# FFN stage rebalanced: last rounding step of the hidden quantiser moved to GPSIMD, ACT/PE/GPSIMD order reworked, earlier-pair max lead shortened, head-set loads moved later

A Trainium2 kernel in raw Bass, reviewed for correctness before it was run.

## The reference

~~~python
import numpy as np
import jax
import jax.numpy as jnp
def _softmax(x, axis=-1):
    return jax.nn.softmax(x, axis=axis)
def _gelu(x):
    return jax.nn.gelu(x, approximate=True)
def _silu(x):
    return jax.nn.silu(x)
def _sigmoid(x):
    return jax.nn.sigmoid(x)
def _layernorm(x, axis=-1, eps=1e-05):
    m = jnp.mean(x, axis=axis, keepdims=True)
    v = jnp.var(x, axis=axis, keepdims=True)
    return (x - m) / jnp.sqrt(v + eps)
def _scatter_add(tgt, idx, src, axis=0):
    return tgt.at[idx].add(src)
def _segment_sum(src, seg, n):
    return jax.ops.segment_sum(src, seg, n)
kernel_name = 'mk_macaron_d1_jaxref_r8_ccf4f0'
def setup_inputs(seed: int=0):
    np.random.seed(seed)
    _w = jnp.asarray
    def _L0_attn_setup():
        import jax, jax.numpy as jnp
        import numpy as np
        D_MODEL, D_K, D_V, H = (128, 64, 64, 16)
        B, N = (2, 256)
        key = jax.random.key(seed)
        ks = jax.random.split(key, 5)
        y = jax.random.normal(ks[0], (B, N, D_MODEL), dtype=jnp.float32)
        Wq = 0.001 * jax.random.normal(ks[1], (H * D_K, D_MODEL), dtype=jnp.float32)
        Wk = 0.001 * jax.random.normal(ks[2], (H * D_K, D_MODEL), dtype=jnp.float32)
        Wv = 0.001 * jax.random.normal(ks[3], (H * D_V, D_MODEL), dtype=jnp.float32)
        Wo = 0.001 * jax.random.normal(ks[4], (D_MODEL, H * D_V), dtype=jnp.float32)
        bq = jnp.zeros((H * D_K,), jnp.float32)
        bk = jnp.zeros((H * D_K,), jnp.float32)
        bv = jnp.zeros((H * D_V,), jnp.float32)
        bo = jnp.zeros((D_MODEL,), jnp.float32)
        return {'y': y, 'Wq': Wq, 'bq': bq, 'Wk': Wk, 'bk': bk, 'Wv': Wv, 'bv': bv, 'Wo': Wo, 'bo': bo}
    _L0_attn_in = _L0_attn_setup()
    def _L0_ffn_setup():
        import jax, jax.numpy as jnp
        import numpy as np
        BLOCK = 16
        _GRID = jnp.array([0.0, 0.5, 1.0, 1.5, 2.0, 3.0, 4.0, 6.0], dtype=jnp.float32)
        _MID = jnp.array([0.25, 0.75, 1.25, 1.75, 2.5, 3.5, 5.0], dtype=jnp.float32)
        def fp4_quant_dequant(x):
            shape = x.shape
            xb = x.reshape(shape[:-1] + (shape[-1] // BLOCK, BLOCK))
            scale = jnp.max(jnp.abs(xb), axis=-1, keepdims=True) / 6.0
            scale = jnp.maximum(scale, jnp.float32(1e-12))
            xn = xb / scale
            idx = jnp.searchsorted(_MID, jnp.abs(xn))
            q = _GRID[idx] * jnp.sign(xn) * scale
            return q.reshape(shape)
        def fp4_linear(x, w):
            xq = fp4_quant_dequant(x)
            wq = fp4_quant_dequant(w)
            return jnp.einsum('bsk,nk->bsn', xq, wq)
        key = jax.random.key(seed)
        k1, k2, k3, k4 = jax.random.split(key, 4)
        H, I = (128, 352)
        x = jax.random.normal(k1, (4, 512, H), dtype=jnp.float32)
        w_gate = jax.random.normal(k2, (I, H), dtype=jnp.float32) * 0.02
        w_up = jax.random.normal(k3, (I, H), dtype=jnp.float32) * 0.02
        w_down = jax.random.normal(k4, (H, I), dtype=jnp.float32) * 0.02
        return {'x': x, 'w_gate': w_gate, 'w_up': w_up, 'w_down': w_down}
    _L0_ffn_in = _L0_ffn_setup()
    _d = {'L0_attn_y': _L0_attn_in['y'], 'L0_attn_Wq': _L0_attn_in['Wq'], 'L0_attn_bq': _L0_attn_in['bq'], 'L0_attn_Wk': _L0_attn_in['Wk'], 'L0_attn_bk': _L0_attn_in['bk'], 'L0_attn_Wv': _L0_attn_in['Wv'], 'L0_attn_bv': _L0_attn_in['bv'], 'L0_attn_Wo': _L0_attn_in['Wo'], 'L0_attn_bo': _L0_attn_in['bo'], 'L0_ffn_w_gate': _L0_ffn_in['w_gate'], 'L0_ffn_w_up': _L0_ffn_in['w_up'], 'L0_ffn_w_down': _L0_ffn_in['w_down']}
    _x0 = _d['L0_attn_y']
    _d['L0_attn_y'] = jax.random.normal(jax.random.fold_in(jax.random.key(seed), 1), (1, 2048, 128), dtype=_x0.dtype)
    del _x0
    return _d
def reference(L0_attn_y, L0_attn_Wq, L0_attn_bq, L0_attn_Wk, L0_attn_bk, L0_attn_Wv, L0_attn_bv, L0_attn_Wo, L0_attn_bo, L0_ffn_w_gate, L0_ffn_w_up, L0_ffn_w_down):
    def _L0_attn_ref(y, Wq, bq, Wk, bk, Wv, bv, Wo, bo):
        import jax, jax.numpy as jnp
        import numpy as np
        D_MODEL, D_K, D_V, H = (128, 64, 64, 16)
        B, N = (2, 256)
        b_s, n, _ = y.shape
        scale = 1.0 / np.sqrt(D_K).astype(np.float32)
        q = (jnp.einsum('bnd,ed->bne', y, Wq) + bq).reshape(b_s, n, H, D_K).transpose(0, 2, 1, 3)
        k = (jnp.einsum('bnd,ed->bne', y, Wk) + bk).reshape(b_s, n, H, D_K).transpose(0, 2, 1, 3)
        v = (jnp.einsum('bnd,ed->bne', y, Wv) + bv).reshape(b_s, n, H, D_V).transpose(0, 2, 1, 3)
        att = jnp.einsum('bhqd,bhkd->bhqk', q, k) * scale
        att = jax.nn.softmax(att, axis=-1)
        out = jnp.einsum('bhqk,bhkd->bhqd', att, v)
        out = out.transpose(0, 2, 1, 3).reshape(b_s, n, H * D_V)
        out = jnp.einsum('bne,de->bnd', out, Wo) + bo
        return out
    def _L0_ffn_ref(x, w_gate, w_up, w_down):
        import jax, jax.numpy as jnp
        import numpy as np
        BLOCK = 16
        _GRID = jnp.array([0.0, 0.5, 1.0, 1.5, 2.0, 3.0, 4.0, 6.0], dtype=jnp.float32)
        _MID = jnp.array([0.25, 0.75, 1.25, 1.75, 2.5, 3.5, 5.0], dtype=jnp.float32)
        def fp4_quant_dequant(x):
            shape = x.shape
            xb = x.reshape(shape[:-1] + (shape[-1] // BLOCK, BLOCK))
            scale = jnp.max(jnp.abs(xb), axis=-1, keepdims=True) / 6.0
            scale = jnp.maximum(scale, jnp.float32(1e-12))
            xn = xb / scale
            idx = jnp.searchsorted(_MID, jnp.abs(xn))
            q = _GRID[idx] * jnp.sign(xn) * scale
            return q.reshape(shape)
        def fp4_linear(x, w):
            xq = fp4_quant_dequant(x)
            wq = fp4_quant_dequant(w)
            return jnp.einsum('bsk,nk->bsn', xq, wq)
        gate = fp4_linear(x, w_gate)
        y = fp4_linear(x, w_up)
        h = jax.nn.silu(gate) * y
        return fp4_linear(h, w_down)
    x = L0_attn_y
    x = x + 0.5 * _L0_ffn_ref(_layernorm(x, axis=-1), L0_ffn_w_gate, L0_ffn_w_up, L0_ffn_w_down)
    x = x + _L0_attn_ref(_layernorm(x, axis=-1), L0_attn_Wq, L0_attn_bq, L0_attn_Wk, L0_attn_bk, L0_attn_Wv, L0_attn_bv, L0_attn_Wo, L0_attn_bo)
    x = x + 0.5 * _L0_ffn_ref(_layernorm(x, axis=-1), L0_ffn_w_gate, L0_ffn_w_up, L0_ffn_w_down)
    return x
_drawn_inputs = setup_inputs
def setup_inputs(seed=0):
    import zlib
    import numpy as np
    out = dict(_drawn_inputs(seed))
    spreads = {'L0_attn_bq': (0.0, 2.0),
     'L0_attn_bk': (0.0, 2.0),
     'L0_attn_bv': (0.0, 0.8),
     'L0_attn_bo': (0.0, 0.1)}
    factors = {'L0_attn_Wq': 64.0,
     'L0_attn_Wk': 64.0,
     'L0_attn_Wv': 22.841,
     'L0_attn_Wo': 8.0,
     'L0_ffn_w_gate': 5.584,
     'L0_ffn_w_up': 5.323,
     'L0_ffn_w_down': 5.332}
    for name, (base, spread) in spreads.items():
        noise = np.random.default_rng([zlib.crc32(name.encode()), seed]).standard_normal(out[name].shape)
        drawn = base * np.exp(spread * noise) if base else spread * noise
        out[name] = jnp.asarray(drawn.astype(out[name].dtype))
    for name, factor in factors.items():
        out[name] = (out[name] * factor).astype(out[name].dtype)
    return out
~~~

## The kernel before

This version passed the check below.

Parts that the change does not touch are left out, as marked.

~~~python
from contextlib import ExitStack
import math
import concourse.bass as bass
from concourse import mybir
F32, F16, BF16, I32 = mybir.dt.float32, mybir.dt.float16, mybir.dt.bfloat16, mybir.dt.int32
ALU, ACT, AX = mybir.AluOpType, mybir.ActivationFunctionType, mybir.AxisListType
P = 128
N, D = 2048, 128
H, DK = 16, 64
E = H * DK
FF = 352
QB = 16
T = N // P
PAIRS = H // 2
FC = 3
FREM = FF - 2 * P
WS = 256.0
VW = 2 * DK + 1
QW = 512
UNITS = N // QW
STEPS = T // 2
HS = UNITS * STEPS
PS = 2 * HS
LEAD = 3
VLEAD = 2
NP = 5
RING = 4
KB4 = N // QW
MXH = T * KB4
OFF = 8
PRE = 2 * OFF
LNP = math.log(256.0)
PQ = 6 * P
OB = 4
MAGIC = 1.5 * 2.0 ** 22
EPS = 1e-5
CREDIT, DMA_CREDIT, OB_CREDIT = 2, 16, 4
def macaron_kernel(nc, y, wq_t, wk_t, wv_t, wo_t, bq, bk, bv, bo, w_gate, w_up, w_down, out):
    ctx = ExitStack()
    with ctx:
        def sb(name, shape, dt):
            return ctx.enter_context(nc.sbuf_tensor(name, shape, dt))
        def sem(name):
            return ctx.enter_context(nc.semaphore(name))
        def dram(name, shape, dt):
            return nc.dram_tensor(name, shape, dt).ap()
# ... lines 47 to 73 left out
        ARENA = 183000 // 4
# ... lines 75 to 86 left out
        OUT_AREA = T * E
# ... lines 88 to 91 left out
        C = area("o", 0)
        o_hi = C(T * E, F16).rearrange("p (t e) -> p t e", t=T)
        o_lo = C(T * E, F16).rearrange("p (t e) -> p t e", t=T)
        B = area("proj", 0)
# ... lines 96 to 103 left out
        C = area("att", OUT_AREA)
# ... lines 105 to 119 left out
        pl = pl_.rearrange("p (r c) -> p r c", r=RING)
        halves = lambda a: a.rearrange("p (a n) -> p a n", a=2)
        qa, ka = halves(qa), halves(ka)
        qb, kb = halves(qb), halves(kb)
        mq, mk = halves(mq), halves(mk)
        A = area("ffn", OUT_AREA)
        xn, t1, t2 = A(T * D), A(T * D), A(T * D)
        xs = A(2 * D)
        xs_hi, xs_lo = A(T * D, F16), A(T * D, F16)
        xt = A(4 * P, F16)
        sil = A(2 * FF)
        hbuf, hm, hq = A(2 * FF), A(2 * FF), A(2 * FF)
        hs_ = A(2 * FF)
        ht = A(2 * FC * P)
        hsc = A(3 * 2 * FF // QB)
        WALL = 2 * FC * P + FF
        wraw, wdq = A(WALL), A(WALL)
        ps = ctx.enter_context(nc.psum_tensor("ps", [P, 8, 512], F32))
        x_in, w_in, p_in, o_in = sem("x_in"), sem("w_in"), sem("p_in"), sem("o_in")
        ident_ready = sem("ident_ready")
        straight = sem("straight")
        sqrt_in, sqrt_out = sem("sqrt_in"), sem("sqrt_out")
        w_quant, w_turned, w_copied = sem("w_quant"), sem("w_turned"), sem("w_copied")
        gu_hi_done, gu_lo_done, bias_done, bias_added = (
            sem("gu_hi_done"), sem("gu_lo_done"), sem("bias_done"), sem("bias_added"))
        bv_spread = sem("bv_spread")
        x_biased, wo_split = sem("x_biased"), sem("wo_split")
        x_codes, pool_chain = sem("x_codes"), sem("pool_chain")
        xs_ready, x_turned, xt_ready = sem("xs_ready"), sem("x_turned"), sem("xt_ready")
        gu_done, sil_done, mul_done = sem("gu_done"), sem("sil_done"), sem("mul_done")
        h_chain, hq_ready, h_turned, ht_ready = sem("h_chain"), sem("hq_ready"), sem("h_turned"), sem("ht_ready")
        down_done, res_done = sem("down_done"), sem("res_done")
        xnt_done, xhi_done, xlo_done = sem("xnt_done"), sem("xhi_done"), sem("xlo_done")
        wsplit = sem("wsplit")
        ones_set = sem("ones_set")
        proj_done, qf_done = sem("proj_done"), sem("qf_done")
        qk_lo = [sem("q_lo_done"), sem("k_lo_done")]
        qk_hi = [sem("q_hi_done"), sem("k_hi_done")]
        qk_out = [[sem("q_out0"), sem("q_out1")], [sem("k_out0"), sem("k_out1")]]
        vproj_done, vf_done, vhi_done, vlo_done, mx_moved = (
            sem("vproj_done"), sem("vf_done"), sem("vhi_done"), sem("vlo_done"), sem("mx_moved"))
        v_out = [sem(f"v_out{s}") for s in range(4)]
        pads = sem("pads")
        set_in = [sem("set_in0"), sem("set_in1")]
        v_in = [sem("v_in0"), sem("v_in1")]
        m_in = [sem("m_in0"), sem("m_in1")]
        mrow_in = [sem("mrow_in0"), sem("mrow_in1")]
        scores, exps, split_v, split_p, pv = sem("scores"), sem("exps"), sem("split_v"), sem("split_p"), sem("pv")
        ring_full, ring_free = sem("ring_full"), sem("ring_free")
        mneg_ready = sem("mneg_ready")
        ocopy, post = sem("ocopy"), sem("post")
        o_turned, othi_done, otlo_done, oproj, y_added = (
            sem("o_turned"), sem("othi_done"), sem("otlo_done"), sem("oproj"), sem("y_added"))
        y_half = sem("y_half")
        out_sem = sem("out_sem")
        block = ctx.enter_context(nc.Block())
        x_rows = y.rearrange("o (t p) d -> p (o t) d", p=P)
        out_rows = out.rearrange("o (t p) d -> p (o t) d", p=P)
        xflat = x[:, :, :].rearrange("p t d -> p (t d)")
        HCH = 9
        def max_work(j):
            at = 2 * (j + OFF)
            par = 1 if at < MXH else (0 if at < 2 * MXH else 1)
            return [(par, (at + i) % MXH) for i in range(2)]
        def pool_share(s, last):
            return 4 * P if last and s >= HS - OFF else PQ
        TURN = (HS - OFF, PS - OFF)
        RING0 = MXH + 1 + PRE
        RINGP = 2 * MXH + 2
        @block.sync
        def _(sp):
            sp.dma_start(x[:, :, :], x_rows).then_inc(x_in, 16)
            for c in range(2):
                sp.dma_start(tiles(wraw[:, 0:3 * P], FC)[:, c, :], w_gate[c * P:(c + 1) * P, :]).then_inc(w_in, 16)
                sp.dma_start(tiles(wraw[:, 3 * P:6 * P], FC)[:, c, :], w_up[c * P:(c + 1) * P, :]).then_inc(w_in, 16)
            sp.dma_start(wraw[0:FREM, 2 * P:3 * P], w_gate[2 * P:FF, :]).then_inc(w_in, 16)
            sp.dma_start(wraw[0:FREM, 5 * P:6 * P], w_up[2 * P:FF, :]).then_inc(w_in, 16)
            sp.dma_start(wraw[:, 6 * P:WALL], w_down).then_inc(w_in, 16)
            for i, w in enumerate((wq_t, wk_t, wv_t)):
# ... lines 199 to 210 left out
            def load_m(row, a):
# ... lines 212 to 215 left out
                sp.dma_start(mk[DK:P, a, :], k_hi[r, :]).then_inc(m_in[a], 16)
            def load_set(row, a):
                r = bass.ds(row, DK)
                sp.dma_start(ka[0:DK, a, :], k_hi[r, :]).then_inc(set_in[a], 16)
# ... lines 220 to 227 left out
            def store_mrow(a):
                sp.dma_start(qb[DK:DK + 1, a, :].rearrange("o (t p) -> o t p", t=T), mrow[:, a, :]
                             ).then_inc(mrow_in[a], 16)
            store_qk(0, 0, slice(0, P))
            store_qk(1, 1, slice(P, 2 * P))
            for s in range(2):
                sp.wait_ge(qk_out[s][0], DMA_CREDIT + 32)
            load_m(0, 0)
            load_m(DK, 1)
            with sp.Fori(0, PAIRS // 2 - 1, 1) as i:
                for b in range(2):
                    store_qk(2 * i + 2 + b, b, bass.ds(2 * P * i + (2 + b) * P, P))
            for b in range(2):
                for s in range(2):
                    sp.wait_ge(qk_out[s][b], DMA_CREDIT + 32 * PAIRS // 2)
            sp.wait_ge(pads, 2)
            load_set(0, 0)
            load_set(DK, 1)
            with sp.Fori(0, T // 4, 1) as i:
                for s in range(4):
                    sp.wait_ge(vlo_done, CREDIT + 4 * i + s + 1)
                    sp.dma_start(v_all[:, bass.ds(4 * i + s, 1), :, :].rearrange("p o h c -> p (o h c)"),
                                 v_st[s]).then_inc(v_out[s], 16)
            for s in range(4):
                sp.wait_ge(v_out[s], DMA_CREDIT + 16 * T // 4)
            load_v(0, 0)
            load_v(1, 1)
            sp.wait_ge(ring_free, CREDIT + MXH + 1)
            store_mrow(0)
            with sp.Fori(0, PAIRS - 1, 1) as p:
                row = sp.snap(p * P + P)
                sp.wait_ge(ring_full, RING0 - PRE + RINGP * p)
                load_m(row, 0)
                sp.wait_ge(ring_free, CREDIT + RING0 + RINGP * p + MXH - PRE + 1)
                store_mrow(1)
                load_m(row + DK, 1)
                sp.wait_ge(scores, PS * p + HS)
                load_set(row, 0)
                sp.wait_ge(pv, CREDIT + PS * p + HS)
                load_v(2 * p + 2, 0)
                sp.wait_ge(ring_free, CREDIT + RING0 + RINGP * p + MXH - PRE + 1 + MXH + 1)
                store_mrow(0)
                sp.wait_ge(scores, PS * p + PS)
                load_set(row + DK, 1)
                sp.wait_ge(pv, CREDIT + PS * p + PS)
                load_v(2 * p + 3, 1)
            sp.wait_ge(ring_free, CREDIT + RING0 + RINGP * (PAIRS - 1) + MXH - PRE + 1)
            store_mrow(1)
            with sp.Fori(0, PAIRS, 1) as i:
                sp.wait_ge(res_done, CREDIT + PAIRS + i + 1)
                sp.dma_start(out_rows[:, bass.ds(2 * i, 2), :], x[:, bass.ds(2 * i, 2), :]).then_inc(out_sem, 16)
            sp.wait_ge(out_sem, 16 * PAIRS)
        @block.gpsimd
        def _(pool):
            for s in (down_done, ht_ready, res_done, *qk_lo, vf_done, qf_done, vlo_done, othi_done, otlo_done,
                      y_added, pv, post, ocopy, h_turned, hq_ready, h_chain, mx_moved,
                      ring_free):
                pool.sem_inc(s, CREDIT)
            pool.sem_inc(oproj, OB_CREDIT)
            for s in (*qk_out[0], *qk_out[1], *v_out):
                pool.sem_inc(s, DMA_CREDIT)
            nc.gpsimd.memset(ident[:, :], 0.0).then_inc(ident_ready, 1)
            pool.wait_ge(ident_ready, 1)
            nc.gpsimd.affine_select(out=ident[:, :], in_=ident[:, :], compare_op=ALU.not_equal, fill=1.0, base=0,
                                    pattern=[[-1, P]], channel_multiplier=1).then_inc(ident_ready, 1)
            pool.wait_ge(ident_ready, 2)
            nc.gpsimd.tensor_copy(ident16[:, :], ident[:, :]).then_inc(ident_ready, 1)
            pool.wait_ge(o_in, 16 * 3)
            nc.gpsimd.tensor_copy(bv_wide[:, :, :], bv_col[:, :].unsqueeze(2).broadcast_to([P, PAIRS, P])
                                  ).then_inc(bv_spread, 1)
            def ffn(k):
                XB = 2 * D // QB
                for i in range(PAIRS):
                    pool.wait_ge(x_codes, 2 * k + min(i, 1) + 1)
                    n = 3 * (PAIRS * k + i)
                    cols = slice(i * 2 * D, (i + 1) * 2 * D)
                    blocks = lambda a: a.rearrange("p (b c) -> p b c", c=QB)
                    scale = qscale[:, i * XB:(i + 1) * XB].unsqueeze(2).broadcast_to([P, XB, QB])
                    nc.gpsimd.tensor_tensor(blocks(xs_hi[:, cols]), blocks(t1[:, cols]), scale, ALU.mult
                                            ).then_inc(pool_chain, 1)
                    pool.wait_ge(pool_chain, n + 1)
                    nc.gpsimd.tensor_tensor(blocks(xs), blocks(t1[:, cols]), scale, ALU.mult
                                            ).then_inc(pool_chain, 1)
                    pool.wait_ge(pool_chain, n + 2)
                    nc.gpsimd.tensor_tensor(xs_lo[:, cols], xs, xs_hi[:, cols], ALU.subtract
                                            ).then_inc(pool_chain, 1)
                    pool.wait_ge(pool_chain, n + 3)
                HB = 2 * FF // QB
                with pool.Fori(0, PAIRS, 1) as i:
                    g = PAIRS * k + i
                    pool.wait_ge(h_turned, CREDIT + g)
                    pool.wait_ge(h_chain, CREDIT + (g + 1) * HCH)
                    nc.gpsimd.tensor_tensor(hs_.rearrange("p (b c) -> p b c", c=QB),
                                            hq.rearrange("p (b c) -> p b c", c=QB),
                                            hsc[:, HB:2 * HB].unsqueeze(2).broadcast_to([P, HB, QB]), ALU.mult
                                            ).then_inc(hq_ready, 1)
            ffn(0)
            pool.wait_ge(p_in, 16 * 5)
            nc.gpsimd.tensor_scalar(wf, wf, WS, 1.0, ALU.mult, ALU.mult).then_inc(wsplit, 1)
            pool.wait_ge(wsplit, 1)
            nc.gpsimd.tensor_copy(w_hi, wf).then_inc(wsplit, 1)
            pool.wait_ge(wsplit, 2)
            nc.gpsimd.tensor_tensor(w_lo, wf, w_hi, ALU.subtract).then_inc(wsplit, 1)
            pool.wait_ge(bias_added, 1)
            nc.gpsimd.tensor_tensor(x[:, :, :], x[:, :, :], bo_all[:, :].unsqueeze(1).broadcast_to([P, T, D]), ALU.add
                                    ).then_inc(x_biased, 1)
            nc.gpsimd.tensor_scalar(wo_sb[:, :, :], wo_sb[:, :, :], WS, 1.0, ALU.mult, ALU.mult).then_inc(wo_split, 1)
            pool.wait_ge(wo_split, 1)
            nc.gpsimd.tensor_copy(wo2[:, :, 0:D], wo_sb[:, :, :]).then_inc(wo_split, 1)
            pool.wait_ge(wo_split, 2)
            nc.gpsimd.tensor_tensor(wo2[:, :, D:2 * D], wo_sb[:, :, :], wo2[:, :, 0:D], ALU.subtract
                                    ).then_inc(wo_split, 1)
            with pool.Fori(0, PAIRS // 2, 1) as i:
                for b in range(2):
                    pool.wait_ge(qk_hi[1], 2 * i + b + 1)
                    nc.gpsimd.tensor_tensor(s_lo[1][b], qf[1][b], s_hi[1][b], ALU.subtract).then_inc(qk_lo[1], 1)
            with pool.Fori(0, T // 4, 1) as i:
                for s in range(4):
                    pool.wait_ge(vhi_done, 4 * i + s + 1)
                    v3 = v_st[s].rearrange("p (h c) -> p h c", h=H)
                    nc.gpsimd.tensor_tensor(v3[:, :, 0:DK], vf[s % 2].rearrange("p (h c) -> p h c", h=H),
                                            v3[:, :, DK:2 * DK], ALU.subtract).then_inc(vlo_done, 1)
            def split(s, p, last=False):
                r, n = s % RING, pool_share(s, last)
                pool.wait_ge(exps, PS * p + s + 1)
                nc.gpsimd.tensor_tensor(pl[:, r, 0:n], pf[:, r, 0:n], pf[:, r, 0:n].bitcast(BF16)[:, 1::2],
                                        ALU.subtract).then_inc(split_p, 1)
            for s in range(LEAD):
                split(s, 0)
# ... lines 357 to 363 left out
        def _(act):
# ... lines 365 to 367 left out
            def copy_x(g):
                act.wait_ge(x_turned, g + 1)
                act.wait_ge(gu_done, g)
                nc.scalar.activation(xt, ps[:, 0, :], ACT.Copy).then_inc(xt_ready, 1)
            def silu(g):
                act.wait_ge(gu_done, g + 1)
                act.wait_ge(mul_done, g)
                nc.scalar.activation(tiles(sil, 2), ps[:, 1:5:2, 0:FF], ACT.Silu, scale=1.0 / WS).then_inc(sil_done, 1)
            def copy_h(g):
                act.wait_ge(h_turned, CREDIT + g + 1)
                act.wait_ge(down_done, CREDIT + g)
                h4 = ht.rearrange("p (t c) -> p t c", t=2)
                nc.scalar.activation(h4[:, :, 0:2 * P], ps[:, 5:7, 0:2 * P], ACT.Copy).then_inc(ht_ready, 1)
                nc.scalar.activation(h4[0:FREM, :, 2 * P:3 * P], ps[0:FREM, 5:7, 2 * P:3 * P],
                                     ACT.Copy).then_inc(ht_ready, 1)
            def ffn(k):
                g0 = PAIRS * k
                copy_x(g0)
                silu(g0)
                copy_x(g0 + 1)
                silu(g0 + 1)
                copy_x(g0 + 2)
                with act.Fori(0, PAIRS - 3, 1) as i:
                    copy_h(g0 + i)
                    silu(g0 + i + 2)
                    copy_x(g0 + i + 3)
                for i in range(PAIRS - 3, PAIRS):
                    copy_h(g0 + i)
                    if i + 2 < PAIRS:
                        silu(g0 + i + 2)
            square_root(0)
            act.wait_ge(w_turned, 1)
            nc.scalar.activation(gu_hi[:, :, :], ps[:, 0:2, 0:FF], ACT.Copy, scale=WS).then_inc(gu_hi_done, 1)
            nc.scalar.activation(wd_t[:, 0:2, :], tiles(ps[:, 2, 0:2 * P], 2), ACT.Copy).then_inc(w_copied, 1)
            nc.scalar.activation(wd_t[0:FREM, 2, :], ps[0:FREM, 2, 2 * P:3 * P], ACT.Copy).then_inc(w_copied, 1)
            ffn(0)
            square_root(1)
            for c in range(4):
                act.wait_ge(xnt_done, c + 1)
                nc.scalar.activation(xt_hi[:, c * QW:(c + 1) * QW], ps[:, c, :], ACT.Copy).then_inc(xhi_done, 1)
            with act.Fori(0, PAIRS // 2, 1) as i:
                for b in range(2):
                    for s in range(2):
                        act.wait_ge(proj_done, 4 * i + 2 * b + s + 1)
                        act.wait_ge(qk_lo[s], CREDIT + 2 * i + b - s)
                        nc.scalar.activation(qf[s][b].rearrange("p (b c) -> p b c", b=4),
                                             ps[:, 4 * s:4 * s + 4, :], ACT.Identity, scale=1.0 / WS,
                                             bias=bqk[:, bass.ds(s * PAIRS + 2 * i + b, 1)]).then_inc(qf_done, 1)
            for s in range(2):
                act.wait_ge(qk_lo[s], CREDIT + PAIRS)
            act.wait_ge(ones_set, 4)
            with act.Fori(0, T // 4, 1) as i:
                for s in range(4):
# ... lines 421 to 423 left out
                    nc.scalar.activation(vf[b].rearrange("p (b c) -> p b c", b=2), ps[:, 2 * b:2 * b + 2, :],
                                         ACT.Copy, scale=1.0 / WS).then_inc(vf_done, 1)
                    act.wait_ge(v_out[s], DMA_CREDIT + 16 * i)
                    act.wait_ge(vf_done, CREDIT + 4 * i + s + 1)
                    nc.scalar.activation(v_st[s].rearrange("p (h c) -> p h c", h=H)[:, :, DK:2 * DK],
                                         vf[b].rearrange("p (h c) -> p h c", h=H), ACT.Copy).then_inc(vhi_done, 1)
            def exp(s, p):
                g = PS * p + s
                act.wait_ge(scores, g + 1)
                if s >= RING:
                    act.wait_ge(pv, CREDIT + g - RING + 1)
                elif not (isinstance(p, int) and p == 0):
                    act.wait_ge(pv, CREDIT + PS * p + s - RING + 1)
                nc.scalar.activation(pf[:, s % RING, :].rearrange("p (b c) -> p b c", b=2),
                                     ps[:, 2 * (s % 2):2 * (s % 2) + 2, :], ACT.Exp, scale=DK ** -0.5,
                                     bias=lnp_col[:, 0:1]).then_inc(exps, 1)
            def copy_o(u, p):
                act.wait_ge(pv, CREDIT + PS * p + (u + 1) * STEPS)
                if isinstance(p, int) and p == 0 and u == 0:
                    pass
                else:
                    act.wait_ge(post, CREDIT + NP * (2 * UNITS * p + u))
                nc.scalar.activation(oc.rearrange("p (b c) -> p b c", b=2), ps[:, 4:6, 0:2 * VW],
                                     ACT.Copy).then_inc(ocopy, 1)
            act.wait_ge(pads, 2)
            for s in range(LEAD):
                exp(s, 0)
# ... lines 451 to 468 left out
        def _(dve):
# ... lines 470 to 480 left out
            def norm(k, dst):
# ... lines 482 to 484 left out
                dve.wait_ge(straight, done[0])
                var, root, inv, quo, both, rstd = (ln_s[:, i, :] for i in range(6))
                nc.vector.tensor_scalar(var, mv[:, :, 1], EPS, None, ALU.add).then_inc(sqrt_in, 1)
                dve.wait_ge(sqrt_out, k + 1)
                link(nc.vector.reciprocal(inv, root))
                link(nc.vector.tensor_tensor(quo, var, inv, ALU.mult))
                link(nc.vector.tensor_tensor(both, quo, root, ALU.add))
                link(nc.vector.tensor_scalar(both, both, 0.5, None, ALU.mult))
                link(nc.vector.reciprocal(rstd, both))
                for t in range(T):
                    loose(nc.vector.tensor_scalar(dst[:, t * D:(t + 1) * D], x[:, t, :], mv[:, t, 0:1],
                                                  rstd[:, t:t + 1], ALU.subtract, ALU.mult))
                dve.wait_ge(straight, done[0])
            def quantise(chain, src, codes, m, inv, scale, am, n):
                blocks = lambda a: a[:, 0:n].rearrange("p (b c) -> p b c", c=QB)
                nb = n // QB
                wide = lambda a: a[:, 0:nb].unsqueeze(2).broadcast_to([P, nb, QB])
                chain(nc.vector.tensor_reduce(am[:, 0:nb], blocks(src), AX.X, ALU.max, apply_absolute_value=True))
                chain(nc.vector.tensor_scalar(scale[:, 0:nb], am[:, 0:nb], 1.0 / 6.0, 1e-12, ALU.mult, ALU.max))
                chain(nc.vector.reciprocal(inv[:, 0:nb], scale[:, 0:nb]))
                chain(nc.vector.tensor_scalar(inv[:, 0:nb], inv[:, 0:nb], 1.0 - 2.0 ** -22, None, ALU.mult))
                chain(nc.vector.tensor_tensor(blocks(codes), blocks(src), wide(inv), ALU.mult))
                chain(nc.vector.tensor_scalar(m[:, 0:n].bitcast(I32), codes[:, 0:n].bitcast(I32), 0x7F800000, None,
                                              ALU.bitwise_and))
                chain(nc.vector.tensor_scalar(m[:, 0:n], m[:, 0:n], 1.0, MAGIC, ALU.max, ALU.mult))
                chain(nc.vector.tensor_tensor(codes[:, 0:n], codes[:, 0:n], m[:, 0:n], ALU.add))
                chain(nc.vector.tensor_tensor(codes[:, 0:n], codes[:, 0:n], m[:, 0:n], ALU.subtract))
            def wide(a, nb):
                return a.unsqueeze(2).broadcast_to([P, nb, QB])
            HB = 2 * FF // QB
            def gate(g):
                dve.wait_ge(sil_done, g + 1)
                dve.wait_ge(h_chain, CREDIT + g * HCH)
                nc.vector.scalar_tensor_tensor(out=tiles(hbuf, 2), in0=ps[:, 2:5:2, 0:FF], scalar=1.0 / WS,
                                               in1=tiles(sil, 2), op0=ALU.mult, op1=ALU.mult
                                               ).then_inc(mul_done, 1)
            def quant_h(g):
                n = [0]
                def chain(ins):
                    n[0] += 1
                    ins.then_inc(h_chain, 1)
                    dve.wait_ge(h_chain, CREDIT + g * HCH + n[0])
                    if n[0] == 1:
                        dve.wait_ge(hq_ready, CREDIT + g)
                dve.wait_ge(mul_done, g + 1)
                am, sc, iv = (hsc[:, i * HB:(i + 1) * HB] for i in range(3))
                quantise(chain, hbuf, hq, hm, iv, sc, am, 2 * FF)
                assert n[0] == HCH
            def residual(g, i):
                dve.wait_ge(down_done, CREDIT + g + 1)
                xx = x[:, bass.ds(2 * i, 2), :]
                nc.vector.scalar_tensor_tensor(out=xx, in0=tiles(ps[:, 7, 0:2 * D], 2), scalar=0.5, in1=xx,
                                               op0=ALU.mult, op1=ALU.add).then_inc(res_done, 1)
            def ffn(k):
                xb = 2 * D // QB
                quantise(link, xn, t1, t2, qinv, qscale, amax, 2 * D)
                dve.sem_inc(x_codes, 1)
                if k == 0:
                    split_weights()
                quantise(link, xn[:, 2 * D:], t1[:, 2 * D:], t2, qinv[:, xb:], qscale[:, xb:], amax[:, xb:],
                         (T - 2) * D)
                dve.sem_inc(x_codes, 1)
                g0 = PAIRS * k
                for i in range(2):
# ... lines 549 to 555 left out
                residual(g0 + PAIRS - 1, PAIRS - 1)
            nc.vector.memset(lnp_col[:, :], LNP).then_inc(pads, 1)
            dve.wait_ge(x_in, 16)
            norm_stats(range(T))
# ... lines 560 to 565 left out
            nc.vector.tensor_tensor(wdq.rearrange("p (b c) -> p b c", c=QB),
                                    t1[:, 0:WALL].rearrange("p (b c) -> p b c", c=QB),
                                    wide(qscale[:, 0:nb], nb), ALU.mult).then_inc(w_quant, 1)
            dve.wait_ge(w_quant, 1)
            def split_weights():
# ... lines 571 to 581 left out
            for c in range(4):
                dve.wait_ge(xhi_done, c + 1)
                nc.vector.tensor_tensor(xt_lo[:, c * QW:(c + 1) * QW], ps[:, c, :],
                                        xt_hi[:, c * QW:(c + 1) * QW], ALU.subtract).then_inc(xlo_done, 1)
            dve.wait_ge(bias_done, 1)
            nc.vector.tensor_tensor(bo_all[:, :], bo_row[:, :], ps[:, 7, 0:D], ALU.add).then_inc(bias_added, 1)
            link(nc.vector.memset(kb[DK:P, :, :], 0.0))
            loose(nc.vector.memset(kb[DK:DK + 1, :, :], 1.0))
            link(nc.vector.memset(qb[DK:P, :, :], 0.0))
            nc.vector.memset(rs, 0.0).then_inc(pads, 1)
            with dve.Fori(0, PAIRS // 2, 1) as i:
                for b in range(2):
# ... lines 594 to 608 left out
            def row_of_max(par, ring, p, n):
                at = RING0 + RINGP * p + ring if p is not None else ring
                dve.wait_ge(ring_free, CREDIT + at)
                nc.vector.tensor_reduce(mneg[:, par, :], mx[:, par, :].rearrange("p (q k) -> p q k", k=KB4),
                                        AX.X, ALU.max, negate=True).then_inc(mneg_ready, 1)
                dve.wait_ge(ring_full, at + 1)
                nc.vector.tensor_copy(mrow[:, par, :], ps[0:T, 6 + ring_slot(ring, p), 0:P]).then_inc(ring_free, 1)
            def split(s, p, last=False):
                r, n = s % RING, pool_share(s, last)
                dve.wait_ge(exps, PS * p + s + 1)
                nc.vector.tensor_tensor(pl[:, r, n:2 * QW], pf[:, r, n:2 * QW],
                                        pf[:, r, n:2 * QW].bitcast(BF16)[:, 1::2],
                                        ALU.subtract).then_inc(split_v, 1)
            def normalise(u, part, p):
                g = 2 * UNITS * p + u
# ... lines 624 to 628 left out
                if part == 0:
                    dve.wait_ge(ocopy, CREDIT + g + 1)
                    nc.vector.reciprocal(rs, o4[:, :, 2 * DK]).then_inc(post, 1)
                    return
                if part > 1:
                    dve.wait_ge(post, CREDIT + NP * g + part)
                if part == 1:
                    nc.vector.tensor_tensor(o3, o4[:, :, 0:DK], o4[:, :, DK:2 * DK], ALU.add).then_inc(post, 1)
                elif part == 2:
                    nc.vector.tensor_tensor(n3, o3, rs.unsqueeze(2).broadcast_to([P, 4, DK]), ALU.mult
                                            ).then_inc(post, 1)
                elif part == 3:
                    nc.vector.tensor_copy(o_hi[here], n3).then_inc(post, 1)
                else:
                    nc.vector.tensor_tensor(o_lo[here], n3, o_hi[here], ALU.subtract).then_inc(post, 1)
            with dve.Fori(0, T // 4, 1) as i:
                dve.wait_ge(mx_moved, CREDIT + i)
                for m in range(4 * KB4):
                    dve.wait_ge(ring_full, 4 * KB4 * i + m + 1)
# ... lines 648 to 650 left out
                nc.vector.tensor_scalar(mx[:, 0, bass.ds(4 * KB4 * i, 4 * KB4)], mx16[:, :], 1.0, None, ALU.mult
                                        ).then_inc(mx_moved, 1)
            dve.wait_ge(mx_moved, CREDIT + T // 4)
            row_of_max(0, MXH, None, 0)
            for m in range(PRE):
# ... lines 656 to 680 left out
            def join(b):
                dve.wait_ge(oproj, OB_CREDIT + PAIRS * (b + 1))
                dve.wait_ge(x_biased, 1)
                for h in range(2):
# ... lines 685 to 688 left out
                    nc.vector.scalar_tensor_tensor(out=xx, in0=o[:, :, h * D:(h + 1) * D], scalar=1.0 / WS, in1=xx,
                                                   op0=ALU.mult, op1=ALU.add
                                                   ).then_inc(y_added if h else y_half, 1)
                dve.wait_ge(y_added, CREDIT + b + 1)
                norm_stats(range(4 * b, 4 * b + 4))
            for b in range(UNITS):
# ... lines 695 to 706 left out
        def _(pe):
# ... lines 708 to 719 left out
            def turn_x(g, i):
                pe.wait_ge(pool_chain, 3 * (g + 1))
                pe.wait_ge(xt_ready, g)
                for h, part in enumerate((xs_hi, xs_lo)):
# ... lines 724 to 727 left out
                last.then_inc(x_turned, 1)
            def gate_up(g):
                pe.wait_ge(xt_ready, g + 1)
                pe.wait_ge(mul_done, g)
# ... lines 732 to 738 left out
                last.then_inc(gu_done, 1)
            def turn_h(g):
                pe.wait_ge(hq_ready, CREDIT + g + 1)
                pe.wait_ge(ht_ready, CREDIT + 2 * g)
                for t in range(2):
                    for c in range(FC):
                        r = P if c < 2 else FREM
                        last = nc.tensor.transpose(ps[0:r, 5 + t, c * P:(c + 1) * P],
                                                   hs_[:, t * FF + c * P:t * FF + c * P + r], ident[:, :])
                last.then_inc(h_turned, 1)
            def down(g):
                pe.wait_ge(ht_ready, CREDIT + 2 * (g + 1))
# ... lines 751 to 754 left out
                        last = nc.tensor.matmul(ps[:, 7, t * D:(t + 1) * D],
                                                ht[0:r, (t * FC + c) * P:(t * FC + c + 1) * P], wd_t[0:r, c, :],
                                                start=(c == 0), stop=(c == FC - 1))
                last.then_inc(down_done, 1)
            def ffn(k):
                g0 = PAIRS * k
                turn_x(g0, 0)
                gate_up(g0)
                turn_x(g0 + 1, 1)
                gate_up(g0 + 1)
                turn_x(g0 + 2, 2)
                with pe.Fori(0, PAIRS - 3, 1) as i:
                    turn_h(g0 + i)
                    gate_up(g0 + i + 2)
                    turn_x(g0 + i + 3, i + 3)
                    down(g0 + i)
                for i in range(PAIRS - 3, PAIRS):
                    turn_h(g0 + i)
                    if i + 2 < PAIRS:
                        gate_up(g0 + i + 2)
                    down(g0 + i)
            pe.wait_ge(w_copied, 2)
            pe.wait_ge(gu_lo_done, 1)
            ffn(0)
            pe.wait_ge(res_done, CREDIT + PAIRS)
            pe.wait_ge(ones_set, 1)
            for c in range(4):
                for t in range(4):
                    last = nc.tensor.transpose(ps[:, c, t * P:(t + 1) * P],
                                               xn_b[:, (4 * c + t) * D:(4 * c + t + 1) * D], ident[:, :])
                last.then_inc(xnt_done, 1)
            pe.wait_ge(o_in, 16 * 3)
            pe.wait_ge(bv_spread, 1)
# ... lines 788 to 807 left out
            with pe.Fori(0, T // 4, 1) as i:
                for s in range(4):
                    pe.wait_ge(vf_done, CREDIT + 4 * i + s - 1)
                    tok = bass.ds(i * 4 * P + s * P, P)
                    for c in range(2):
                        o = ps[:, 2 * (s % 2) + c, :]
                        w = slice(2 * E + c * QW, 2 * E + (c + 1) * QW)
                        for n, (a, b) in enumerate(((xt_hi, w_hi), (xt_hi, w_lo), (xt_lo, w_hi))):
# ... lines 816 to 818 left out
                            if n != 1:
                                m = 2 * c + n // 2
                                pe.wait_ge(ring_free, CREDIT + 4 * KB4 * i + KB4 * s + m - 1)
                                nc.tensor.matmul(ps[:, 6 + m % 2, :], mq[:, 0, tok], mk[:, 0, m * QW:(m + 1) * QW],
                                                 start=True, stop=True).then_inc(ring_full, 1)
            pe.wait_ge(vlo_done, CREDIT + T)
            def slot(ring, p):
# ... lines 826 to 856 left out
            def weigh(j, i, p):
                a, k, r = j // HS, j % STEPS, j % RING
                g = PS * p + j
                if i == 0:
# ... lines 861 to 864 left out
                  if k == 0 and not (isinstance(p, int) and p == 0 and j == 0):
                    pe.wait_ge(ocopy, CREDIT + 2 * UNITS * p + j // STEPS)
                for q in range(4):
                    cols = slice(i * QW + q * P, i * QW + (q + 1) * P)
# ... lines 869 to 875 left out
                if i == 1:
                    last.then_inc(pv, 1)
            turn_max(0, MXH, None, 0)
            pe.wait_ge(m_in[1], 64)
# ... lines 880 to 905 left out
            pair(PAIRS - 1, True)
            pe.wait_ge(post, CREDIT + NP * 2 * UNITS * PAIRS)
            pe.wait_ge(ocopy, CREDIT + 2 * UNITS * PAIRS)
            pe.wait_ge(wo_split, 3)
            with pe.Fori(0, UNITS // 2, 1) as i:
# ... lines 911 to 921 left out
                for n in range(2 * PAIRS):
# ... lines 923 to 927 left out
                    if c == 0:
                        pe.wait_ge(y_added, CREDIT + 2 * i + b - 1)
                    for t in range(4):
                        o = ps[:, 4 + 2 * b + t // 2, (t % 2) * 2 * D:(t % 2 + 1) * 2 * D]
# ... lines 932 to 938 left out
_INS = ["y", "wq_t", "wk_t", "wv_t", "wo_t", "bq", "bk", "bv", "bo", "w_gate", "w_up", "w_down"]
def kernel(L0_attn_y, L0_attn_Wq, L0_attn_bq, L0_attn_Wk, L0_attn_bk, L0_attn_Wv, L0_attn_bv, L0_attn_Wo,
# ... lines 941 to 953 left out
    args = [nc.dram_tensor(f"in_{n}", arrays[n].shape, mybir.dt.from_np(arrays[n].dtype), kind="ExternalInput").ap()
            for n in _INS]
    out = nc.dram_tensor("out_0", (1, N, D), F32, kind="ExternalOutput").ap()
# ... lines 957 to 960 left out
~~~

## The change

The FFN loop should run with less waiting. The vector engine drops the final subtraction of the hidden quantiser, and GPSIMD takes codes and scales into its own buffers `hd` and `hsc2`, so the vector engine can start the next pair before the dequantised tile has been transposed. GPSIMD interleaves the x and h dequantisation, while PE and ACT put the gate/up work ahead of the transpose work. In attention, the row-max lead shrinks from 8 steps to 6, and the first head-set loads move behind the V stores.

~~~diff
--- before.py
+++ after.py
@@ -26,9 +26,9 @@
 NP = 5
 RING = 4
 KB4 = N // QW
 MXH = T * KB4
-OFF = 8
+OFF = 6
 PRE = 2 * OFF
 LNP = math.log(256.0)
 PQ = 6 * P
 OB = 4
@@ -131,8 +131,9 @@
         hbuf, hm, hq = A(2 * FF), A(2 * FF), A(2 * FF)
         hs_ = A(2 * FF)
         ht = A(2 * FC * P)
         hsc = A(3 * 2 * FF // QB)
+        hsc2, hd = A(2 * FF // QB), A(2 * FF)
         WALL = 2 * FC * P + FF
         wraw, wdq = A(WALL), A(WALL)
         ps = ctx.enter_context(nc.psum_tensor("ps", [P, 8, 512], F32))
         x_in, w_in, p_in, o_in = sem("x_in"), sem("w_in"), sem("p_in"), sem("o_in")
@@ -143,8 +144,9 @@
         gu_hi_done, gu_lo_done, bias_done, bias_added = (
             sem("gu_hi_done"), sem("gu_lo_done"), sem("bias_done"), sem("bias_added"))
         bv_spread = sem("bv_spread")
         x_biased, wo_split = sem("x_biased"), sem("wo_split")
+        h_taken = sem("h_taken")
         x_codes, pool_chain = sem("x_codes"), sem("pool_chain")
         xs_ready, x_turned, xt_ready = sem("xs_ready"), sem("x_turned"), sem("xt_ready")
         gu_done, sil_done, mul_done = sem("gu_done"), sem("sil_done"), sem("mul_done")
         h_chain, hq_ready, h_turned, ht_ready = sem("h_chain"), sem("hq_ready"), sem("h_turned"), sem("ht_ready")
@@ -175,9 +177,9 @@
         block = ctx.enter_context(nc.Block())
         x_rows = y.rearrange("o (t p) d -> p (o t) d", p=P)
         out_rows = out.rearrange("o (t p) d -> p (o t) d", p=P)
         xflat = x[:, :, :].rearrange("p t d -> p (t d)")
-        HCH = 9
+        HCH = 8
         def max_work(j):
             at = 2 * (j + OFF)
             par = 1 if at < MXH else (0 if at < 2 * MXH else 1)
             return [(par, (at + i) % MXH) for i in range(2)]
@@ -239,16 +241,16 @@
                     store_qk(2 * i + 2 + b, b, bass.ds(2 * P * i + (2 + b) * P, P))
             for b in range(2):
                 for s in range(2):
                     sp.wait_ge(qk_out[s][b], DMA_CREDIT + 32 * PAIRS // 2)
-            sp.wait_ge(pads, 2)
-            load_set(0, 0)
-            load_set(DK, 1)
             with sp.Fori(0, T // 4, 1) as i:
                 for s in range(4):
                     sp.wait_ge(vlo_done, CREDIT + 4 * i + s + 1)
                     sp.dma_start(v_all[:, bass.ds(4 * i + s, 1), :, :].rearrange("p o h c -> p (o h c)"),
                                  v_st[s]).then_inc(v_out[s], 16)
+            sp.wait_ge(pads, 2)
+            load_set(0, 0)
+            load_set(DK, 1)
             for s in range(4):
                 sp.wait_ge(v_out[s], DMA_CREDIT + 16 * T // 4)
             load_v(0, 0)
             load_v(1, 1)
@@ -279,9 +281,9 @@
             sp.wait_ge(out_sem, 16 * PAIRS)
         @block.gpsimd
         def _(pool):
             for s in (down_done, ht_ready, res_done, *qk_lo, vf_done, qf_done, vlo_done, othi_done, otlo_done,
-                      y_added, pv, post, ocopy, h_turned, hq_ready, h_chain, mx_moved,
+                      y_added, pv, post, ocopy, h_turned, h_taken, hq_ready, h_chain, mx_moved,
                       ring_free):
                 pool.sem_inc(s, CREDIT)
             pool.sem_inc(oproj, OB_CREDIT)
             for s in (*qk_out[0], *qk_out[1], *v_out):
@@ -294,34 +296,42 @@
             nc.gpsimd.tensor_copy(ident16[:, :], ident[:, :]).then_inc(ident_ready, 1)
             pool.wait_ge(o_in, 16 * 3)
             nc.gpsimd.tensor_copy(bv_wide[:, :, :], bv_col[:, :].unsqueeze(2).broadcast_to([P, PAIRS, P])
                                   ).then_inc(bv_spread, 1)
+            def dequant_x(k, i):
+                XB = 2 * D // QB
+                n = 3 * (PAIRS * k + i)
+                cols = slice(i * 2 * D, (i + 1) * 2 * D)
+                blocks = lambda a: a.rearrange("p (b c) -> p b c", c=QB)
+                scale = qscale[:, i * XB:(i + 1) * XB].unsqueeze(2).broadcast_to([P, XB, QB])
+                pool.wait_ge(x_codes, 2 * k + min(i, 1) + 1)
+                nc.gpsimd.tensor_tensor(blocks(xs_hi[:, cols]), blocks(t1[:, cols]), scale, ALU.mult
+                                        ).then_inc(pool_chain, 1)
+                pool.wait_ge(pool_chain, n + 1)
+                nc.gpsimd.tensor_tensor(blocks(xs), blocks(t1[:, cols]), scale, ALU.mult
+                                        ).then_inc(pool_chain, 1)
+                pool.wait_ge(pool_chain, n + 2)
+                nc.gpsimd.tensor_tensor(xs_lo[:, cols], xs, xs_hi[:, cols], ALU.subtract
+                                        ).then_inc(pool_chain, 1)
+                pool.wait_ge(pool_chain, n + 3)
+            def dequant_h(g):
+                HB = 2 * FF // QB
+                pool.wait_ge(h_chain, CREDIT + (g + 1) * HCH)
+                nc.gpsimd.tensor_copy(hsc2, hsc[:, HB:2 * HB]).then_inc(h_taken, 1)
+                nc.gpsimd.tensor_tensor(hd, hq, hm, ALU.subtract).then_inc(h_taken, 1)
+                pool.wait_ge(h_turned, CREDIT + g)
+                pool.wait_ge(h_taken, CREDIT + 2 * (g + 1))
+                nc.gpsimd.tensor_tensor(hs_.rearrange("p (b c) -> p b c", c=QB),
+                                        hd.rearrange("p (b c) -> p b c", c=QB),
+                                        hsc2.unsqueeze(2).broadcast_to([P, HB, QB]), ALU.mult
+                                        ).then_inc(hq_ready, 1)
             def ffn(k):
-                XB = 2 * D // QB
+                for i in range(3):
+                    dequant_x(k, i)
                 for i in range(PAIRS):
-                    pool.wait_ge(x_codes, 2 * k + min(i, 1) + 1)
-                    n = 3 * (PAIRS * k + i)
-                    cols = slice(i * 2 * D, (i + 1) * 2 * D)
-                    blocks = lambda a: a.rearrange("p (b c) -> p b c", c=QB)
-                    scale = qscale[:, i * XB:(i + 1) * XB].unsqueeze(2).broadcast_to([P, XB, QB])
-                    nc.gpsimd.tensor_tensor(blocks(xs_hi[:, cols]), blocks(t1[:, cols]), scale, ALU.mult
-                                            ).then_inc(pool_chain, 1)
-                    pool.wait_ge(pool_chain, n + 1)
-                    nc.gpsimd.tensor_tensor(blocks(xs), blocks(t1[:, cols]), scale, ALU.mult
-                                            ).then_inc(pool_chain, 1)
-                    pool.wait_ge(pool_chain, n + 2)
-                    nc.gpsimd.tensor_tensor(xs_lo[:, cols], xs, xs_hi[:, cols], ALU.subtract
-                                            ).then_inc(pool_chain, 1)
-                    pool.wait_ge(pool_chain, n + 3)
-                HB = 2 * FF // QB
-                with pool.Fori(0, PAIRS, 1) as i:
-                    g = PAIRS * k + i
-                    pool.wait_ge(h_turned, CREDIT + g)
-                    pool.wait_ge(h_chain, CREDIT + (g + 1) * HCH)
-                    nc.gpsimd.tensor_tensor(hs_.rearrange("p (b c) -> p b c", c=QB),
-                                            hq.rearrange("p (b c) -> p b c", c=QB),
-                                            hsc[:, HB:2 * HB].unsqueeze(2).broadcast_to([P, HB, QB]), ALU.mult
-                                            ).then_inc(hq_ready, 1)
+                    dequant_h(PAIRS * k + i)
+                    if i + 3 < PAIRS:
+                        dequant_x(k, i + 3)
             ffn(0)
             pool.wait_ge(p_in, 16 * 5)
             nc.gpsimd.tensor_scalar(wf, wf, WS, 1.0, ALU.mult, ALU.mult).then_inc(wsplit, 1)
             pool.wait_ge(wsplit, 1)
@@ -387,15 +397,15 @@
                 copy_x(g0 + 1)
                 silu(g0 + 1)
                 copy_x(g0 + 2)
                 with act.Fori(0, PAIRS - 3, 1) as i:
+                    silu(g0 + i + 2)
                     copy_h(g0 + i)
-                    silu(g0 + i + 2)
                     copy_x(g0 + i + 3)
                 for i in range(PAIRS - 3, PAIRS):
-                    copy_h(g0 + i)
                     if i + 2 < PAIRS:
                         silu(g0 + i + 2)
+                    copy_h(g0 + i)
             square_root(0)
             act.wait_ge(w_turned, 1)
             nc.scalar.activation(gu_hi[:, :, :], ps[:, 0:2, 0:FF], ACT.Copy, scale=WS).then_inc(gu_hi_done, 1)
             nc.scalar.activation(wd_t[:, 0:2, :], tiles(ps[:, 2, 0:2 * P], 2), ACT.Copy).then_inc(w_copied, 1)
@@ -494,9 +504,9 @@
                 for t in range(T):
                     loose(nc.vector.tensor_scalar(dst[:, t * D:(t + 1) * D], x[:, t, :], mv[:, t, 0:1],
                                                   rstd[:, t:t + 1], ALU.subtract, ALU.mult))
                 dve.wait_ge(straight, done[0])
-            def quantise(chain, src, codes, m, inv, scale, am, n):
+            def quantise(chain, src, codes, m, inv, scale, am, n, whole=True):
                 blocks = lambda a: a[:, 0:n].rearrange("p (b c) -> p b c", c=QB)
                 nb = n // QB
                 wide = lambda a: a[:, 0:nb].unsqueeze(2).broadcast_to([P, nb, QB])
                 chain(nc.vector.tensor_reduce(am[:, 0:nb], blocks(src), AX.X, ALU.max, apply_absolute_value=True))
@@ -507,9 +517,10 @@
                 chain(nc.vector.tensor_scalar(m[:, 0:n].bitcast(I32), codes[:, 0:n].bitcast(I32), 0x7F800000, None,
                                               ALU.bitwise_and))
                 chain(nc.vector.tensor_scalar(m[:, 0:n], m[:, 0:n], 1.0, MAGIC, ALU.max, ALU.mult))
                 chain(nc.vector.tensor_tensor(codes[:, 0:n], codes[:, 0:n], m[:, 0:n], ALU.add))
-                chain(nc.vector.tensor_tensor(codes[:, 0:n], codes[:, 0:n], m[:, 0:n], ALU.subtract))
+                if whole:
+                    chain(nc.vector.tensor_tensor(codes[:, 0:n], codes[:, 0:n], m[:, 0:n], ALU.subtract))
             def wide(a, nb):
                 return a.unsqueeze(2).broadcast_to([P, nb, QB])
             HB = 2 * FF // QB
             def gate(g):
@@ -523,13 +534,13 @@
                 def chain(ins):
                     n[0] += 1
                     ins.then_inc(h_chain, 1)
                     dve.wait_ge(h_chain, CREDIT + g * HCH + n[0])
-                    if n[0] == 1:
-                        dve.wait_ge(hq_ready, CREDIT + g)
+                    if n[0] in (1, 4):
+                        dve.wait_ge(h_taken, CREDIT + 2 * g - 1 + n[0] // 4)
                 dve.wait_ge(mul_done, g + 1)
                 am, sc, iv = (hsc[:, i * HB:(i + 1) * HB] for i in range(3))
-                quantise(chain, hbuf, hq, hm, iv, sc, am, 2 * FF)
+                quantise(chain, hbuf, hq, hm, iv, sc, am, 2 * FF, whole=False)
                 assert n[0] == HCH
             def residual(g, i):
                 dve.wait_ge(down_done, CREDIT + g + 1)
                 xx = x[:, bass.ds(2 * i, 2), :]
@@ -763,16 +774,16 @@
                 turn_x(g0 + 1, 1)
                 gate_up(g0 + 1)
                 turn_x(g0 + 2, 2)
                 with pe.Fori(0, PAIRS - 3, 1) as i:
+                    gate_up(g0 + i + 2)
                     turn_h(g0 + i)
-                    gate_up(g0 + i + 2)
                     turn_x(g0 + i + 3, i + 3)
                     down(g0 + i)
                 for i in range(PAIRS - 3, PAIRS):
-                    turn_h(g0 + i)
                     if i + 2 < PAIRS:
                         gate_up(g0 + i + 2)
+                    turn_h(g0 + i)
                     down(g0 + i)
             pe.wait_ge(w_copied, 2)
             pe.wait_ge(gu_lo_done, 1)
             ffn(0)
~~~

## The check

The check is the build for the chip, then a run in the instruction-level simulator with its race detector on. The run must end, and the outputs must be finite and agree with the reference within bounds. The ways it can end:

A. it passes
B. a data race: two accesses to the same memory (SBUF, PSUM or DRAM) that nothing orders, a PSUM bank conflict among them
C. a semaphore race: a wait that different increments can meet, or an increment or clear that is not ordered with a wait and can change what the wait sees
D. deadlock or hang: instructions wait on each other for ever, whether the build finds the cycle, the simulator stops, or the run times out
E. NaN or inf turns up in an output or on the way
F. wrong values: finite, but they differ from the reference by more than the check allows
G. a read of memory that was never written or still holds another tile's data, or an access out of bounds
H. the build refuses the kernel: no space, an operand or instruction that the hardware rules do not allow, or a check of the builder such as low-precision accumulation
I. the chip stops the program with an error

## The review, before the run

**Order of the FFN engines.** PE trip i is now `gate_up(i+2)`, `turn_h(i)`, `turn_x(i+3)`, `down(i)`. ACT trip i is `silu(i+2)`, `copy_h(i)`, `copy_x(i+3)`.
- `gate_up(2)` needs `xt_ready` 3 and `mul_done` 2. `copy_x(2)` and `gate(1)` supply both without any transpose of h.
- `silu(2)` needs `gu_done` 3, which comes first in PE's trip.
- `turn_x(3)` needs `pool_chain` 12, issued after `dequant_h(0)`, which needs only `quant_h(0)`.
- The tail i=5..7 matches on both engines. No cycle found.

**DVE to GPSIMD on `hsc`, `hq`, `hm`.** `HCH = 8` matches the eight chained operations with `whole=False`.
- The wait is `CREDIT + 2 * g - 1 + n[0] // 4`. At n=1 it is CREDIT+2g-1, so copy(g-1) is done before the scale is overwritten.
- At n=4 it is CREDIT+2g, so the subtraction (g-1) is done before `hq` and `hm` are overwritten.
- At g=0 the values are 1 and 2, covered by the added credit.
- Operation 1 writes only the `am` third of `hsc`, which GPSIMD does not read.
- One engine raises `h_taken` in program order, as with `split_p`.

**`hs_`.** It is rewritten only after `pool.wait_ge(h_turned, CREDIT + g)`. Safe.

**`hd` and `hsc2`: least trust.** Both are single buffers. Call the last multiply of `dequant_h(g)` T(g); it reads both. The next `dequant_h(g+1)` overwrites them with the copy and the subtraction. These stand before the `h_turned` wait and behind only `pool.wait_ge(h_chain, CREDIT + (g + 1) * HCH)`.
- `h_chain` does not imply T(g). The old `hq_ready` wait in `quant_h` is gone. `quant_h(g+1)` now needs only copy(g) and subtraction(g).
- `gate_up(g+1)` precedes `turn_h(g)` on PE, so that route does not carry T(g) either.
- For i = 0..4, `dequant_x(k, i + 3)` lies between, and its `pool_chain` waits follow T(g). They order it if completion on one engine is in order.
- For i = 5 and 6 there is no `dequant_x`. T(5) against copy(6)/sub(6), and T(6) against copy(7)/sub(7), have only GPSIMD program order between them. `h_taken` counts copies and subtractions, never T.
- The existing code puts a wait on such same-engine reuse: `dve.wait_ge(mx_moved, CREDIT + i)` before `mx16` is refilled, `dve.wait_ge(w_quant, 1)` before `t1` is reused, and `link` on the first `kb` memset.
- Hardware may well survive a write after a read on the same partitions. A detector that wants a completion wait would report it. Moving the `h_turned` wait above the copy would close it, as would a wait on `hq_ready`.

**`xs`, `t1`, `qscale`.** `xs` is guarded by the n+1..n+3 waits. The late `dequant_x(7)` still precedes `turn_x(7)` and `residual(7)`, so the next quantise cannot overtake it.

**OFF = 6.** PRE is 12, TURN is (26, 58), RING0 is 77 (odd as before, when it was 81), RINGP is 130.
- `max_work` gives 52 items for half 1, 64 for half 0 and 12 for the next half 1: 128, plus two turns.
- The SP waits use the same constants. The turns lie 6 steps ahead of the half and the pair boundary, more than LEAD = 3. GPSIMD and DVE share `pool_share`.

**`load_set` moved.** Scores start after PE's `vlo_done` wait, and V projection needs no set. The `qk_out` waits still precede the loads. Counts are unchanged.

**Space and shapes.** The FFN area grows by 752 floats to 16120, against 45750 - 16384 = 29366. `hsc2` is 44 columns, broadcast to [P, 44, 16]. Post-FFN users of the region follow `residual(7)`; part of the layout is not shown.

**Numerics.** `hd = hq - hm` is the same fp32 subtraction on another engine. Both inputs are written before use.

Chances: A 0.38, B 0.50, C 0.03, D 0.04, E 0.01, F 0.02, G 0.01, H 0.01, I 0.00.

Forecast: B

## The result

The version failed with a data race.

~~~text
RaceCondition: Single-core race (core 0)
WRITE(arena) without proper synchronization with prior op READ(arena) which is Pool instruction #51, but this WRITE is only synchronized with Pool instructions through #50.
Prior Instruction I-452 :  PL TensorTensor wait:S[h_taken]>=14 out=[dt.float32@arena_set+27904:[[45750, 128], [1, 704]]] in=[dt.float32@arena_set+29560:[[45750, 128], [1, 704]], dt.float32@arena_set+29512:[[45750, 128], [1, 44], [0, 16]]] op=AluOpType.mult  update:S[hq_ready]++1
Current Instruction I-454 :  PL TensorCopy wait:S[h_chain]>=58 out=[dt.float32@arena_set+29512:[[45750, 128], [1, 44]]] in=[dt.float32@arena_set+29420:[[45750, 128], [1, 44]]]  update:S[h_taken]++1
~~~

## The repair

A later version passed the same check. Against the failing version:

~~~diff
--- before.py
+++ after.py
@@ -310,18 +310,19 @@
                 nc.gpsimd.tensor_tensor(blocks(xs), blocks(t1[:, cols]), scale, ALU.mult
                                         ).then_inc(pool_chain, 1)
                 pool.wait_ge(pool_chain, n + 2)
                 nc.gpsimd.tensor_tensor(xs_lo[:, cols], xs, xs_hi[:, cols], ALU.subtract
                                         ).then_inc(pool_chain, 1)
                 pool.wait_ge(pool_chain, n + 3)
             def dequant_h(g):
                 HB = 2 * FF // QB
                 pool.wait_ge(h_chain, CREDIT + (g + 1) * HCH)
+                pool.wait_ge(hq_ready, CREDIT + g)
                 nc.gpsimd.tensor_copy(hsc2, hsc[:, HB:2 * HB]).then_inc(h_taken, 1)
                 nc.gpsimd.tensor_tensor(hd, hq, hm, ALU.subtract).then_inc(h_taken, 1)
                 pool.wait_ge(h_turned, CREDIT + g)
                 pool.wait_ge(h_taken, CREDIT + 2 * (g + 1))
                 nc.gpsimd.tensor_tensor(hs_.rearrange("p (b c) -> p b c", c=QB),
                                         hd.rearrange("p (b c) -> p b c", c=QB),
                                         hsc2.unsqueeze(2).broadcast_to([P, HB, QB]), ALU.mult
                                         ).then_inc(hq_ready, 1)
             def ffn(k):
~~~

## Why

**The lines.** The change gives GPSIMD two single buffers, `hsc2` and `hd`. `dequant_h(g)` fills them with the copy and the subtraction. Its last multiply, T(g), then reads them into `hs_` and raises `hq_ready`. The next call overwrites both behind only `pool.wait_ge(h_chain, CREDIT + (g + 1) * HCH)`. The `h_turned` wait stands after the copy and the subtraction, so it comes too late to protect them.

**The trips in the message.** CREDIT is 2 and HCH is 8.
- The prior instruction waits for `h_taken` >= 14. From `CREDIT + 2 * (g + 1)`, g = 5, so it is T(5). It reads 44 words at 29512 (`hsc2`) and 704 words at 29560 (`hd`).
- The current instruction waits for `h_chain` >= 58. From `CREDIT + (g + 1) * HCH`, g = 6, so it is copy(6). It writes the 44 words at 29512.

This is a write after a read on one engine, with no wait between the two that covers the completion of T(5).

**Why the ordering stops one instruction short.** `h_chain` reaches 58 when the eighth operation of `quant_h(6)` completes. Before that, after its fourth operation, DVE waited for `h_taken` at 2 + 12 - 1 + 1 = 14, which is sub(5). Copy(6) therefore inherits everything through sub(5), the instruction just before T(5). That fits "only synchronized with Pool instructions through #50", with T(5) as #51.

PE does not help. `quant_h(6)` needs `gate_up(6)`, which follows `turn_h(3)`, so that route carries T(3) at most.

**Why not earlier.** After `dequant_h(0)` to `dequant_h(4)`, the loop runs `dequant_x(k, i + 3)`. Its `pool_chain` waits name Pool instructions later than T(g), and through them T(g) is covered. At i = 5 the condition `if i + 3 < PAIRS` is false (5 + 3 = 8), so copy(6) follows T(5) directly.

**What the version before had.** It had no intermediate buffers. Its one multiply read `hq` and `hsc`, and DVE held its overwrites behind `dve.wait_ge(hq_ready, CREDIT + g)`. The change replaced that with `h_taken` waits. These protect `hq`, `hm` and the scale third of `hsc`, but say nothing about T(g).

**The repair.** It adds one line before the copy: `pool.wait_ge(hq_ready, CREDIT + g)`. In the printed code, apart from the initial credit, only T raises `hq_ready`, so CREDIT + g means T(0) to T(g-1) have completed. For g = 6 the value is 8, and T(5) supplies the last count.

The line orders the `hsc2` copy, and the `hd` subtraction behind it, after the previous reader. That is a true completion order, so it cures the fault rather than hiding it. It adds no cycle: T(g-1) is earlier in GPSIMD's own code and does not depend on the new wait. The later version passed.

**Lines with nothing to do with it.** `OFF = 6`, the moved `load_set` calls and the swapped ACT and PE orders are untouched by the repair. In the old PE order `gate_up(6)` would follow `turn_h(4)`, still short of T(5). The waits on `n[0] in (1, 4)` are correct for what they guard.

**Not settled.** The tool reports one pair. Sub(6) against T(5) on `hd`, the pair at T(6) and copy(7), and the same trips in `ffn(1)` have the same gap as far as the printed lines show. No run reported them separately.

## On a chip

Probably only the checker objects: T(5) and copy(6) both run on GPSIMD, and each partition reads and writes only its own words of `hsc2`. The Trainium skill's GPSIMD Engine Reference says each core starts the next instruction when it has finished its own share, and warns about data that a different core wrote, which is not the case here. It gives no explicit promise for a write after a read within one core, and no chip run is shown.

## The review in hindsight

The review named the cause and chose the right letter. The deciding step was to ask of the two new buffers what orders T(g) before the next copy, and then to go through the trips instead of stopping at the first ones: "For i = 5 and 6 there is no `dequant_x`." The sentence after it names T(5) against copy(6), exactly the pair in the message.

It also closed the other routes: `h_taken` "counts copies and subtractions, never T", the `hq_ready` wait was gone from `quant_h`, and PE's `gate_up` runs ahead of `turn_h`. Its condition that the `pool_chain` waits cover trips 0 to 4 fits the first report coming at g = 5.

Of its two suggested cures, the wait on `hq_ready` is the one that passed. Moving the `h_turned` wait above the copy was not run; by the code it should also order the pair, since `turn_h(g-1)` waits for T(g-1).

The chances left A at 0.38, apparently because of doubt whether the detector orders instructions on one engine by program order alone. The waits on the kernel's existing same-engine chains, which the review cited, were the evidence against that.

## What to carry to other kernels

When a change splits one step into a copy plus a later use, check what orders reuse of the new buffer: the next fill must come after the last reader's completion, even when both run on one engine. A semaphore raised by the fill can guard reuse of the source and the start of the reader, but it does not say that the new buffer has been read. Check the last trips of a loop with conditional work separately, since waits inside that work may be the only thing that orders the earlier trips.
